# A change to a kernel

A Trainium2 kernel in raw Bass. Each change is traced through the code before it is run; then its result is given, and at the end why.

## The inputs

From the reference program:

~~~python
kernel_name = 'mk_perceiver_d2_seqx_r8_9b854c'
~~~

The reference program's inputs, by name, type and shape:

~~~text
x: float32 [128, 32, 128]
ctx_1024: float32 [128, 257, 128]
mask_1x1xSxS2_fk0: float32 [1, 1, 32, 257]
mask_BxS2_bk0: bool [128, 257]
L0_attn_w_qkv: float32 [128, 3072]
L0_attn_w_out: float32 [1024, 128]
L0_attn_b_out: float32 [128]
L0_ffn_ln1_weight: float32 [128]
L0_ffn_ln1_bias: float32 [128]
L0_ffn_ln2_weight: float32 [128]
L0_ffn_ln2_bias: float32 [128]
L0_ffn_qkv_weight: float32 [192, 128]
L0_ffn_proj_weight: float32 [128, 128]
L0_ffn_router_weight: float32 [128, 8]
L0_ffn_moe_w1: float32 [8, 128, 256]
L0_ffn_moe_w2: float32 [8, 256, 128]
L1_xattn_Wq: float32 [128, 128]
L1_xattn_Wk: float32 [128, 128]
L1_xattn_Wv: float32 [128, 128]
L1_xattn_Wo: float32 [128, 128]
L1_attn_norm_w: float32 [128]
L1_attn_Wq: float32 [128, 1024]
L1_attn_Wkv: float32 [128, 1024]
L1_attn_Wout: float32 [512, 128]
L1_attn_q_gamma: float32 [16, 64]
L1_attn_k_gamma: float32 [8, 64]
L1_ffn_w1s: float32 [128, 512]
L1_ffn_w2s: float32 [128, 512]
L1_ffn_w3s: float32 [512, 128]
L1_ffn_W1: float32 [8, 128, 512]
L1_ffn_W2: float32 [8, 128, 512]
L1_ffn_W3: float32 [8, 512, 128]
L1_ffn_Wg: float32 [128, 8]
~~~

## The kernel

This version passes the check below. Parts that the changes do not touch are left out, as marked.

~~~python
from contextlib import ExitStack
import numpy as np
import concourse.bass as bass
from concourse import mybir
ALU = mybir.AluOpType
ACT = mybir.ActivationFunctionType
F32 = mybir.dt.float32
U8 = mybir.dt.uint8
U32 = mybir.dt.uint32
AX = mybir.AxisListType.X
P = 128
B, S, D = 128, 32, 128
# ... lines 13 to 15 left out
JC = 86
NJ = 3
JR = 96
JP = NJ * JC
# ... lines 20 to 31 left out
def wait(eng, sem, value):
    if isinstance(value, int) and value <= 0:
        return
    eng.wait_ge(sem, value)
def wait_apart(eng, sem, value):
    wait(eng, sem, value)
    if not isinstance(value, int):
        eng.wait_ge(sem, 1)
# ... lines 40 to 50 left out
def warm_up(pe, k, bank, n):
    for _ in range(n):
        pe.matmul(bank[:, :], k.ident[:, :], k.X[:, 0:4, :], start=True, stop=True)
# ... lines 54 to 115 left out
        def sb(name, shape, dt=F32):
            return ctx.enter_context(nc.sbuf_tensor("glu_" + name, shape, dt))
        sems = []
        def sem(name):
            sems.append(ctx.enter_context(nc.semaphore("glu_" + name)))
            return sems[-1]
# ... lines 122 to 170 left out
            def transpose(t, slot):
                pe.wait_ge(normed, t + 1)
                wait(pe, xt_ready, t)
                pe.transpose(pX[:, 0:P], xn[slot % 2][:, :], k.ident[:, :]).then_inc(turned, 1)
# ... lines 175 to 272 left out
            def add(t, slot):
                dve.wait_ge(y_ready, t + 1)
                residual_tile(dve, k, t, pY[:, 0:D], added, 2 * t)
# ... lines 276 to 294 left out
def spread(ap, n):
    return ap.unsqueeze(2).broadcast_to([ap.shape[0], ap.shape[1], n])
def stage_linear_attention(nc, k, wqkv, wout, bout):
    H, DH = 16, 64
    HALF = 8
    W = HALF * DH
    NC = W // P
    SCALE = DH ** -0.5
    with ExitStack() as ctx:
        def sb(name, shape, dt=F32):
            return ctx.enter_context(nc.sbuf_tensor("lin_" + name, shape, dt))
        sems = []
        def sem(name):
            sems.append(ctx.enter_context(nc.semaphore("lin_" + name)))
            return sems[-1]
# ... lines 310 to 316 left out
        qT = [sb(f"q_T{i}", [P, NC, P]) for i in range(2)]
# ... lines 318 to 327 left out
        pQ, pK, pV, pQT = k.bank[0:4]
        pB = k.bank[4:8]
        OC, MC = slice(0, P), slice(P, 2 * P)
        pA, pX, pY = pB[0:2], pB[2], pB[3]
        weights = sem("weights_loaded")
# ... lines 333 to 335 left out
        q_made, k_made, v_made = sem("q_made"), sem("k_made"), sem("v_made")
# ... lines 337 to 340 left out
        v_copied = sem("v_copied")
# ... lines 342 to 356 left out
        def _(pe):
# ... lines 358 to 398 left out
            def o(t, h):
                u = unit(t, h)
                pe.wait_ge(v_copied, u + 1)
# ... lines 402 to 447 left out
        def _(act):
            def x_copy(t, slot):
                act.wait_ge(turned, t + 1)
                wait(act, v_made, 2 * (t - 2) + 2)
                act.activation(xT[slot][:, :], pX[:, MC], ACT.Copy).then_inc(xt_ready, 1)
            def o_copy(t, slot, h):
                act.wait_ge(o_made, unit(t, h) + 1)
                wait(act, y_made, t - 1)
                for b in range(BT):
                    act.activation(oT[slot][:, h, :, S * b:S * b + S], pB[b][:, OC].rearrange("p (c n) -> p c n", n=S),
                                   ACT.Copy).then_inc(o_copied, 1)
            def a_copy(t, h):
                u = unit(t, h)
                wait(act, o_made, u - 1)
                for half in range(2):
                    act.wait_ge(a_made, 2 * u + 1 + half)
                    act.activation(am[h][:, half::2, :], pA[half][:, MC].rearrange("p (g n) -> p g n", n=S),
                                   ACT.Copy).then_inc(a_copied, 1)
            def qt_copy(t, h):
# ... lines 467 to 469 left out
                act.activation(qT[h][:, :, :], pQT[:, :].rearrange("p (c n) -> p c n", n=P), ACT.Copy).then_inc(qt_copied, 1)
            def body(t, slot, first, last):
                if first:
                    x_copy(t, slot)
                for h in range(2):
# ... lines 475 to 482 left out
                    act.wait_ge(v_made, u + 1)
                    wait(act, o_made, u - 1)
                    act.activation(vs[h][:, :], pV[:, :], ACT.Copy, scale=SCALE).then_inc(v_copied, 1)
# ... lines 486 to 499 left out
        def _(pool):
            def k_norm(u, h):
                pool.wait_ge(krec, u + 1)
                k3 = ks[h][:, :, :].rearrange("p c (b n) -> p (c b) n", n=S)
                pool.tensor_tensor(k3, k3, spread(rk[h][:, :], S), ALU.mult).then_inc(knorm, 1)
# ... lines 505 to 521 left out
        def _(dve):
            def norm(t, slot):
                wait(dve, turned, t - 1)
                dve.tensor_scalar(xn[slot][:, :], k.X[:, t, :], k.MV[:, t, 0:1], k.RSTD[:, ts(t, 1)],
                                  ALU.subtract, ALU.mult).then_inc(normed, 1)
            def add(t):
                dve.wait_ge(y_made, t + 1)
                dve.wait_ge(biased, t + 1)
                residual_tile(dve, k, t, pY[:, MC], added, 2 * t)
            def k_sum(u, h):
                dve.wait_ge(kexp, u + 1)
                dve.tensor_reduce(kz[h][:, :], ks[h][:, :, :].rearrange("p c (b n) -> p (c b) n", n=S),
                                  AX, ALU.add).then_inc(ksum, 1)
# ... lines 535 to 537 left out
            def body(t, slot, first, last):
# ... lines 539 to 541 left out
                for h in range(2):
# ... lines 543 to 545 left out
                    dve.tensor_reduce(qm[h][:, :], q3, AX, ALU.max).then_inc(qmax, 1)
# ... lines 547 to 552 left out
                    dve.tensor_tensor(qs[h][:, :, :], q3, spread(qm[h][:, :], DH), ALU.subtract).then_inc(qshift, 1)
                    if h or not first:
                        k_sum(u - 1, 1 - h)
                    dve.wait_ge(k_made, u + 1)
                    k3 = pK[:, :].rearrange("p (c n) -> p c n", n=S)
                    dve.tensor_reduce(km[h][:, :], k3, AX, ALU.max).then_inc(kmax, 1)
# ... lines 559 to 562 left out
                    dve.tensor_tensor(ks[h][:, :, :].rearrange("p c (b n) -> p (c b) n", n=S), k3,
                                      spread(km[h][:, :], S), ALU.subtract).then_inc(kshift, 1)
                    dve.wait_ge(qexp, u + 1)
                    dve.tensor_reduce(qz[h][:, :], qs[h][:, :, :], AX, ALU.add).then_inc(qsum, 1)
# ... lines 567 to 574 left out
def stage_clamped_attention(nc, k, wq, wkv, wout, gamma, normw, causal):
    H, DH = 8, 64
    KH = 4
    NQ, NK = H * DH // P, KH * DH // P
    CLAMP = 50.0
    SCALE = DH ** -0.5
    V1 = DH + 1
    with ExitStack() as ctx:
        def sb(name, shape, dt=F32):
            return ctx.enter_context(nc.sbuf_tensor("gqa_" + name, shape, dt))
        sems = []
        def sem(name):
            sems.append(ctx.enter_context(nc.semaphore("gqa_" + name)))
            return sems[-1]
# ... lines 589 to 603 left out
        qk = [sb(f"qk_unit{i}", [P, (H + KH) * DH]) for i in range(2)]
        qT = [sb(f"q_T{i}", [P, NQ, P]) for i in range(2)]
        kT = [sb(f"k_T{i}", [P, NK, P]) for i in range(2)]
        va = [sb(f"v_ones{i}", [P, KH, V1]) for i in range(2)]
# ... lines 608 to 614 left out
        pQ, pKV, pT0, pT1 = k.bank[0:4]
        pS, pO = k.bank[4:6], k.bank[6:8]
# ... lines 617 to 619 left out
        weights = sem("weights_loaded")
# ... lines 621 to 624 left out
        copied, squared, v_copied = sem("qk_copied"), sem("squared"), sem("v_copied")
        ssum, smin, rnorm, scaled = sem("norm2_done"), sem("norm2_min_done"), sem("rnorm_done"), sem("qk_scaled")
        t_made, qt_copied, kt_copied = sem("qk_transposed"), sem("qT_copied"), sem("kT_copied")
        s_made, tanhed, exped, masked = sem("scores_made"), sem("tanh_done"), sem("exp_done"), sem("p_masked")
        pv_made, recip, onorm, osum = sem("pv_made"), sem("recip_done"), sem("o_normed"), sem("o_summed")
        ot_made, ot_copied, y_made = sem("o_transposed"), sem("oT_copied"), sem("y_made")
# ... lines 631 to 634 left out
        def ago(t, h, n):
            return (t - (n - h + 1) // 2, (h - n) % 2)
# ... lines 637 to 643 left out
        def _(pe):
            def x_transpose(t, slot):
                pe.wait_ge(normed, t + 1)
                wait(pe, tanhed, 2 * t - 2)
                pe.transpose(pS[0][:, XC], xn[slot][:, :], k.ident[:, :]).then_inc(turned, 1)
# ... lines 649 to 652 left out
            def kv(t, slot, h):
                wait(pe, v_copied, unit(t, h))
                pe.matmul(pKV[:, :], xT[slot][:, :], w_kv[:, h, :], start=True, stop=True).then_inc(kv_made, 1)
            def qk_transpose(t, h, turns):
                u = unit(t, h)
                pe.wait_ge(scaled, 2 * u + 2)
                wait(pe, qt_copied, u)
                wait(pe, kt_copied, u)
                wait(pe, ot_copied, turns)
# ... lines 662 to 665 left out
                m.then_inc(t_made, 1)
            def scores(t, h):
                u = unit(t, h)
                pe.wait_ge(qt_copied, u + 1)
                pe.wait_ge(kt_copied, u + 1)
                wait(pe, tanhed, u)
                pe.sem_inc(pe_waited, 1)
                for c in range(NK):
                    for part in range(2):
                        r = slice(DH * part, DH * part + DH)
                        for b in range(BT):
                            n = slice(S * b, S * b + S)
                            m = pe.matmul(pS[part][n, 2 * S * c:2 * S * c + 2 * S], kT[h][r, c, n],
                                          qT[h][r, 2 * c:2 * c + 2, n], start=True, stop=True)
                m.then_inc(s_made, 1)
            def pv(t, h):
                u = unit(t, h)
                pe.wait_ge(masked, u + 1)
                wait(pe, onorm, u)
                pe.sem_inc(pe_waited, 1)
                for part in range(2):
                    for i in range(4):
                        for b in range(BT):
                            n = slice(S * b, S * b + S)
                            m = pe.matmul(pO[part][n, i * V1:(i + 1) * V1], pm[h][n, 4 * part + i, :],
                                          va[h][n, 2 * (i // 2) + part, :], start=True, stop=True)
                m.then_inc(pv_made, 1)
            def o_transpose(t, slot, copies):
                pe.wait_ge(osum, 2 * t + 2)
                pe.wait_ge(qt_copied, copies)
                for c in range(2 * NK):
                    m = pe.transpose(pT0[:, c * P:(c + 1) * P], os_[slot][:, c // NK, 2 * (c % NK):2 * (c % NK) + 2, :],
                                     k.ident[:, :])
                m.then_inc(ot_made, 1)
            def y(t, slot, tanhs):
                pe.wait_ge(ot_copied, t + 1)
# ... lines 702 to 706 left out
            def body(t, slot, first, last):
# ... lines 708 to 711 left out
                third = not isinstance(t, int) or t >= 2
# ... lines 713 to 731 left out
                if last:
# ... lines 733 to 738 left out
                    pv(t, 1)
                    o_transpose(t, slot, u)
# ... lines 741 to 744 left out
        def _(act):
            def x_copy(t, slot):
                act.wait_ge(turned, t + 1)
                wait(act, kv_made, 2 * (t - 2) + 2)
                act.activation(xT[slot][:, :], pS[0][:, XC], ACT.Copy, scale=nw[:, 0:1]).then_inc(xt_ready, 1)
            def kt_copy(t, h):
                u = unit(t, h)
                act.wait_ge(t_made, u + 1)
                wait(act, s_made, u - 1)
                act.activation(kT[h][:, :, :], pT1[:, 0:NK * P].rearrange("p (c n) -> p c n", n=P),
                               ACT.Copy).then_inc(kt_copied, 1)
            def probs(t, h):
                u = unit(t, h)
                act.wait_ge(s_made, u + 1)
                act.activation(th[h][:, :, :], scores_both, ACT.Tanh, scale=1.0 / CLAMP).then_inc(tanhed, 1)
                act.wait_ge(tanhed, u + 1)
                wait(act, masked, u - 1)
                act.activation(ex[h][:, :, :], th[h][:, :, :].rearrange("p k (i q) -> p (k i) q", q=S), ACT.Exp,
                               scale=CLAMP * SCALE).then_inc(exped, 1)
            def o_copy(t, slot):
                act.wait_ge(ot_made, t + 1)
                wait(act, y_made, t - 1)
                act.activation(oT[slot][:, :], pT0[:, :], ACT.Copy).then_inc(ot_copied, 1)
            def body(t, slot, first, last):
# ... lines 769 to 771 left out
                third = not isinstance(t, int) or t >= 2
                for h in range(2):
                    u = unit(t, h)
                    act.wait_ge(q_made, u + 1)
                    wait(act, t_made, u - 1)
                    act.activation(qk[h][:, 0:H * DH], pQ[:, :], ACT.Copy).then_inc(copied, 1)
# ... lines 778 to 780 left out
                    act.activation(qk[h][:, H * DH:], pKV[:, 0:KH * DH], ACT.Copy).then_inc(copied, 1)
                    act.activation(sq[h][:, H * DH:], pKV[:, 0:KH * DH], ACT.Square).then_inc(squared, 1)
                    if h == 0 and third:
                        o_copy(t - 2, slot)
# ... lines 785 to 789 left out
                    act.activation(va[h][:, :, 0:DH], pKV[:, KH * DH:].rearrange("p (g d) -> p g d", d=DH),
                                   ACT.Copy).then_inc(v_copied, 1)
                    if h or not first:
                        kt_copy(*ago(t, h, 1))
                        probs(*ago(t, h, 1))
                if last:
                    o_copy(t - 1, 1 - slot)
                    kt_copy(t, 1)
                    probs(t, 1)
                    o_copy(t, slot)
            steps(act, NT, body)
        @block.gpsimd
        def _(pool):
            def o_sum(t, slot, h):
                u = unit(t, h)
                pool.wait_ge(onorm, u + 1)
                if h == 0:
                    wait(pool, ot_made, t - 1)
# ... lines 808 to 810 left out
            def p_mask(t, h):
# ... lines 812 to 814 left out
                pool.tensor_tensor(pm[h][:, :, :], ex[h][:, :, :], mask[:, :].unsqueeze(1).broadcast_to([P, H, S]),
                                   ALU.mult).then_inc(masked, 1)
            def body(t, slot, first, last):
                if first:
                    pool.wait_ge(weights, 96)
                    for i in range(2):
                        pool.memset(va[i][:, :, DH:V1], 1.0).then_inc(const_set, 1)
                    pool.memset(half_neg[:, :], -0.5).then_inc(const_set, 1)
                    pool.wait_ge(const_set, 3)
                for h in range(2):
                    u = unit(t, h)
                    if not first and not (h == 0 and isinstance(t, int) and t < 2):
                        o_sum(*((t - 1, 1 - slot, 0) if h else (t - 2, slot, 1)))
                    if not first:
                        p_mask(*ago(t, h, 2))
                    pool.wait_ge(smin, u + 1)
                    wait(pool, scaled, 2 * u - 2)
# ... lines 832 to 840 left out
        def _(dve):
            def norm(t, slot):
                wait(dve, turned, t - 1)
                dve.tensor_scalar(xn[slot][:, :], k.X[:, t, :], k.MV[:, t, 0:1], k.RSTD[:, ts(t, 1)],
                                  ALU.subtract, ALU.mult).then_inc(normed, 1)
            def scale(t, h):
# ... lines 847 to 849 left out
                q3 = qk[h][:, 0:H * DH].rearrange("p (g d) -> p g d", d=DH)
                k3 = qk[h][:, H * DH:].rearrange("p (g d) -> p g d", d=DH)
                dve.tensor_tensor(q3, q3, spread(rn[h][:, 0:H], DH), ALU.mult).then_inc(scaled, 1)
                dve.tensor_tensor(k3, k3, spread(rn[h][:, H:H + KH], DH), ALU.mult).then_inc(scaled, 1)
            def qt_copy(t, h):
                u = unit(t, h)
                dve.wait_ge(t_made, u + 1)
                wait(dve, s_made, u - 1)
                dve.tensor_tensor(qT[h][:, :, :], pT0[:, 0:NQ * P].rearrange("p (c n) -> p c n", n=P),
                                  spread(gqk[:, h, :], P), ALU.mult).then_inc(qt_copied, 1)
            def o_norm(t, h):
                u = unit(t, h)
                dve.wait_ge(pv_made, u + 1)
                dve.reciprocal(rs[h][:, :, :], out_both[:, :, :, DH]).then_inc(recip, 1)
                dve.wait_ge(recip, u + 1)
                wait(dve, osum, u - 1)
                dve.tensor_tensor(on[h][:, :, :, :], out_both[:, :, :, 0:DH],
                                  rs[h][:, :, :].unsqueeze(3).broadcast_to([P, 2, 4, DH]), ALU.mult).then_inc(onorm, 1)
            def add(t):
                dve.wait_ge(y_made, t + 1)
                residual_tile(dve, k, t, pS[1][:, YC], added, 2 * t)
            def body(t, slot, first, last):
                third = not isinstance(t, int) or t >= 2
                if first:
# ... lines 874 to 877 left out
                    for i in range(2):
                        dve.tensor_tensor(gqk[:, i, :].rearrange("p (c g) -> p c g", g=2),
                                          gsc[:, i, 0:NQ].rearrange("p (c g) -> p c g", g=2),
                                          spread(gsc[:, i, NQ:NQ + NK], 2), ALU.mult).then_inc(gamma_done, 1)
                    dve.wait_ge(gamma_done, 3)
                    norm(t, slot)
                for h in range(2):
# ... lines 885 to 887 left out
                    if h or not first:
                        scale(*ago(t, h, 1))
                    dve.wait_ge(squared, 2 * u + 2)
                    dve.tensor_reduce(ss[h][:, :], sq[h][:, :].rearrange("p (g d) -> p g d", d=DH), AX,
# ... lines 892 to 895 left out
                    if h and third:
                        add(t - 2)
                    if h or not first:
                        qt_copy(*ago(t, h, 1))
                    if not first:
                        o_norm(*ago(t, h, 2))
                if last:
                    scale(t, 1)
                    qt_copy(t, 1)
                    o_norm(t, 0)
                    add(t - 1)
                    o_norm(t, 1)
                    add(t)
            steps(dve, NT, body)
def stage_hidden(nc, k):
    with ExitStack() as ctx:
# ... lines 912 to 915 left out
        def _(dve):
            def norm(t):
                dve.tensor_scalar(k.HID[:, t, :], k.X[:, t, :], k.MV[:, t, 0:1], k.RSTD[:, ts(t, 1)],
                                  ALU.subtract, ALU.mult).then_inc(normed, 1)
# ... lines 920 to 927 left out
def stage_norm_transpose(nc, k, name, src, affine, router=None):
    with ExitStack() as ctx:
        def sb(nm, shape, dt=F32):
            return ctx.enter_context(nc.sbuf_tensor(f"{name}_{nm}", shape, dt))
        def sem(nm):
            return k.semaphore(f"{name}_{nm}")
# ... lines 934 to 937 left out
        pT, pL = k.bank[0:2], k.bank[2:4]
        loads = [(wb[:, :], affine)] if affine is not None else []
        loads += [(wr[:, :], router)] if router is not None else []
        weights = sem("weights_loaded")
# ... lines 942 to 951 left out
        def _(pe):
# ... lines 953 to 956 left out
            def body(t, slot, first, last):
# ... lines 958 to 961 left out
                pe.transpose(pT[slot][:, 0:P], xn[slot][:, :], k.ident[:, :]).then_inc(turned, 1)
# ... lines 963 to 969 left out
        def _(act):
            def body(t, slot, first, last):
# ... lines 972 to 977 left out
                if affine is not None:
                    act.activation(xT[slot][:, :], pT[slot][:, 0:P], ACT.Identity, bias=wb[:, 1:2],
                                   scale=wb[:, 0:1]).then_inc(copied, 1)
                else:
                    act.activation(xT[slot][:, :], pT[slot][:, 0:P], ACT.Copy).then_inc(copied, 1)
            steps(act, NT, body)
        @block.gpsimd
        def _(pool):
            def body(t, slot, first, last):
                wait_apart(pool, copied, t + 1)
                pool.tensor_copy(k.LT[:, t, :], xT[slot][:, :]).then_inc(kept, 1)
            steps(pool, NT, body)
        @block.vector
        def _(dve):
            def norm(t, slot):
                wait(dve, turned, t - 1)
                dve.tensor_scalar(xn[slot][:, :], src[:, t, :], k.MV[:, t, 0:1], k.RSTD[:, ts(t, 1)],
                                  ALU.subtract, ALU.mult).then_inc(normed, 1)
            def keep_logits(t, slot):
                wait_apart(dve, l_made, t + 1)
                dve.tensor_copy(k.LG[:, t, :], pL[slot][:, 0:8]).then_inc(l_copied, 1)
            def body(t, slot, first, last):
                if first:
                    norm(t, slot)
                if not last:
                    norm(t + 1, 1 - slot)
                if router is not None and not first:
                    keep_logits(t - 1, 1 - slot)
                if router is not None and last:
                    keep_logits(t, slot)
            steps(dve, NT, body)
def stage_batch_attention(nc, k, wq, wkr, wv, head_diag, causal_add):
    G, QH, HD = 4, 4, 8
    V1 = HD + 1
    SCALE = HD ** -0.5
    with ExitStack() as ctx:
        def sb(name, shape, dt=F32):
            return ctx.enter_context(nc.sbuf_tensor("bat_" + name, shape, dt))
        sems = []
        def sem(name):
# ... lines 1018 to 1027 stand in the diff
        mx = [sb(f"max{g}", [P, QH]) for g in range(G)]
# ... lines 1029 to 1051 stand in the diff
                             (cadd[:, :], causal_add)):
                sp.dma_start(dst, src).then_inc(weights, 16)
            sp.wait_ge(weights, 80)
        @block.tensor
        def _(pe):
# ... lines 1057 to 1081 stand in the diff
                for i in range(QH):
                    o = (g * QH + i) * V1
# ... lines 1084 to 1188 stand in the diff
                dve.reciprocal(rs[:, :], o3[:, :, HD]).then_inc(recip, 1)
                dve.wait_ge(recip, s + 1)
                wait(dve, ot_made, s)
                dve.tensor_tensor(ao[:, :, :], o3[:, :, 0:HD], spread(rs[:, :], HD), ALU.mult).then_inc(o_normed, 1)
# ... lines 1193 to 1211 stand in the diff
def stage_projection(nc, k, wproj):
    with ExitStack() as ctx:
        def sb(name, shape, dt=F32):
            return ctx.enter_context(nc.sbuf_tensor("prj_" + name, shape, dt))
        def sem(name):
            return k.semaphore("prj_" + name)
        w = sb("w", [P, D])
        at = [sb(f"o_T{i}", [P, P]) for i in range(2)]
        pY = k.bank[0:2]
        weights, staged, made, chain, summed = (sem(n) for n in (
            "weights_loaded", "o_staged", "made", "chain", "x_summed"))
        block = ctx.enter_context(nc.Block())
        @block.sync
        def _(sp):
            sp.dma_start(w[:, :], wproj).then_inc(weights, 16)
            sp.wait_ge(weights, 16)
        @block.scalar
        def _(act):
            def body(t, slot, first, last):
                wait_apart(act, made, t - 1)
                act.activation(at[slot][:, :], k.AT[:, t, :], ACT.Copy).then_inc(staged, 1)
            steps(act, NT, body)
        @block.tensor
        def _(pe):
            def body(t, slot, first, last):
                if first:
                    pe.wait_ge(weights, 16)
                pe.wait_ge(staged, t + 1)
                wait(pe, chain, 2 * (t - 2) + 1)
                pe.matmul(pY[slot][:, 0:D], at[slot][:, :], w[:, :], start=True, stop=True).then_inc(made, 1)
            steps(pe, NT, body)
        @block.vector
        def _(dve):
            def body(t, slot, first, last):
                dve.wait_ge(made, t + 1)
                dve.tensor_tensor(k.HID[:, t, :], k.HID[:, t, :], pY[slot][:, 0:D], ALU.add).then_inc(chain, 1)
                wait_apart(dve, chain, 2 * t + 1)
# ... lines 1249 to 1256 left out
def first_of(dve, link, tmp, onehot, values, top, down):
    link(dve.tensor_tensor(tmp, values, spread(top, 8), ALU.is_equal))
    link(dve.tensor_tensor(tmp, tmp, down.unsqueeze(1).broadcast_to([P, NT, 8]), ALU.mult))
    link(dve.tensor_reduce(top, tmp, AX, ALU.max))
    link(dve.tensor_tensor(onehot, tmp, spread(top, 8), ALU.is_equal))
def stage_route_two(nc, k, earlier, countdown):
    E = 8
    CAP = -(-(B * S * 2 * 5) // (E * 4))
    with ExitStack() as ctx:
        def sb(name, shape, dt=F32):
            return ctx.enter_context(nc.sbuf_tensor("top2_" + name, shape, dt))
        def sem(name):
            return k.semaphore("top2_" + name)
# ... lines 1270 to 1275 left out
        pR, pC = k.bank[0], k.bank[1]
        weights, ones_set, chain, exped, sel_ready, ranked = (sem(n) for n in (
            "weights_loaded", "ones_set", "chain", "exp_done", "selected_ready", "ranks_made"))
# ... lines 1279 to 1286 left out
        def _(pool):
            pool.memset(ones[:, :], 1.0).then_inc(ones_set, 1)
# ... lines 1289 to 1293 left out
        def _(pe):
            pe.wait_ge(weights, 32)
            pe.wait_ge(ones_set, 1)
# ... lines 1297 to 1300 left out
        def _(dve):
# ... lines 1302 to 1307 left out
            link(dve.tensor_reduce(top[:, :], k.LG[:, :, :], AX, ALU.max))
            dve.tensor_tensor(pr[:, :, :], k.LG[:, :, :], spread(top[:, :], E), ALU.subtract).then_inc(shifted, 1)
            dve.wait_ge(exped, 1)
            link(dve.tensor_reduce(tot[:, :], pr[:, :, :], AX, ALU.add))
            link(dve.reciprocal(tot[:, :], tot[:, :]))
            link(dve.tensor_tensor(pr[:, :, :], pr[:, :, :], spread(tot[:, :], E), ALU.mult))
            link(dve.tensor_reduce(top[:, :], pr[:, :, :], AX, ALU.max))
# ... lines 1315 to 1318 left out
            link(dve.tensor_reduce(top2[:, :], k.COMB[:, :, :], AX, ALU.max))
# ... lines 1320 to 1324 left out
            link(dve.tensor_tensor(pr[:, :, :], pr[:, :, :], spread(tot[:, :], E), ALU.mult))
# ... lines 1326 to 1333 left out
            link(dve.tensor_tensor(tmp[:, :, :], acc[a][:, :, :], pC[:, 0:NT * E].rearrange("p (t e) -> p t e", e=E),
                                   ALU.subtract))
# ... lines 1336 to 1339 left out
def stage_experts_two(nc, k, w1d, w2d):
# ... lines 1341 to 1344 left out
    with ExitStack() as ctx:
        def sb(name, shape, dt=F32):
            return ctx.enter_context(nc.sbuf_tensor("moe_" + name, shape, dt))
        sems = []
        def sem(name):
            sems.append(ctx.enter_context(nc.semaphore("moe_" + name)))
            return sems[-1]
# ... lines 1352 to 1354 left out
        pH = (k.bank[0:2], k.bank[2:4])
        pY = k.bank[4:6]
        weights = sem("weights_loaded")
# ... lines 1358 to 1424 left out
def stage_route_one(nc, k, earlier, countdown, counts):
    E = 8
    with ExitStack() as ctx:
        def sb(name, shape, dt=F32):
            return ctx.enter_context(nc.sbuf_tensor("top1_" + name, shape, dt))
        def sem(name):
            return k.semaphore("top1_" + name)
# ... lines 1432 to 1439 left out
        pR, pC = k.bank[0], k.bank[1]
        weights, chain, ones_set, sel_ready, ranked, rows = (sem(n) for n in (
            "weights_loaded", "chain", "ones_set", "selected_ready", "ranks_made", "rows_normed"))
# ... lines 1443 to 1450 left out
        def _(pool):
            pool.memset(ones[:, :], 1.0).then_inc(ones_set, 1)
            for t in range(NT):
                pool.tensor_scalar(k.XN[:, t, :], k.X[:, t, :], k.MV[:, t, 0:1], k.RSTD[:, t:t + 1],
                                   ALU.subtract, ALU.mult).then_inc(rows, 1)
        @block.tensor
        def _(pe):
            pe.wait_ge(weights, 48)
            pe.wait_ge(ones_set, 1)
# ... lines 1460 to 1463 left out
        def _(dve):
# ... lines 1465 to 1470 left out
            link(dve.tensor_reduce(top[:, :], k.LG[:, :, :], AX, ALU.max))
# ... lines 1472 to 1483 left out
            link(dve.tensor_tensor(full[:, :, :], spread(need[:, :], NT),
                                   at[:, 0:NT].unsqueeze(1).broadcast_to([P, E, NT]), ALU.is_gt))
            link(dve.tensor_reduce(ends[0][:, :], full[:, :, :], AX, ALU.add))
# ... lines 1487 to 1505 left out
def stage_shared_expert(nc, k, w1d, w2d, w3d, expert_weights, xs):
# ... lines 1507 to 1510 left out
    with ExitStack() as ctx:
        def sb(name, shape, dt=F32):
            return ctx.enter_context(nc.sbuf_tensor("glx_" + name, shape, dt))
        sems = []
        def sem(name):
            sems.append(ctx.enter_context(nc.semaphore("glx_" + name)))
            return sems[-1]
# ... lines 1518 to 1523 left out
        weights = sem("weights_loaded")
# ... lines 1525 to 1614 left out
            def add(b, par, e):
                ye = E * b + e
                dve.wait_ge(y_made, NF * ye + NF)
                for i in range(TB):
                    t = b * TB + i
                    y = pY[(par + e) % 2][:, i * D:(i + 1) * D]
                    if e:
                        dve.wait_ge(added, TB * (ye - 1) + i + 1)
                    if e < E - 1:
                        dve.scalar_tensor_tensor(out=k.X[:, t, :], in0=y, scalar=k.COMB[:, t, e:e + 1],
                                                 in1=k.X[:, t, :], op0=ALU.mult, op1=ALU.add).then_inc(added, 1)
                    else:
                        dve.tensor_tensor(k.X[:, t, :], k.X[:, t, :], y, ALU.add).then_inc(added, 1)
# ... lines 1628 to 1639 left out
def stage_slot_tiles(nc, k, w1, w2, w3, xs, ys):
# ... lines 1641 to 1643 left out
    with ExitStack() as ctx:
        def sb(name, shape, dt=F32):
            return ctx.enter_context(nc.sbuf_tensor("slt_" + name, shape, dt))
        sems = []
        def sem(name):
            sems.append(ctx.enter_context(nc.semaphore("slt_" + name)))
            return sems[-1]
# ... lines 1651 to 1654 left out
        pT, pA, pB, pG, pY = k.bank[0:2], k.bank[2:4], k.bank[4:6], k.bank[6], k.bank[7]
# ... lines 1656 to 1681 left out
        def _(pe):
            def expert(t):
                return pe.value_load(k.TE[0:1, ts(t, 1)], min_val=0, max_val=7)
            def transpose(t, slot):
                pe.wait_ge(landed[slot], 16 * (t // WAYS + 1) if isinstance(t, int) else
                           16 * ((t - slot) // WAYS + 1))
                wait(pe, xt_ready, t - 1)
                pe.transpose(pT[slot % 2][:, 0:P], xr[slot][:, :], k.ident[:, :]).then_inc(turned, 1)
# ... lines 1690 to 1727 left out
        def _(act):
            def x_copy(t, slot):
                act.wait_ge(turned, t + 1)
                wait(act, h_made, 2 * (t - 1))
                act.activation(xT[slot % 2][:, :], pT[slot % 2][:, 0:P], ACT.Copy).then_inc(xt_ready, 1)
            def y_copy(t, slot):
# ... lines 1734 to 1736 left out
                act.activation(yo[slot % 2][:, :], pY[:, 0:D], ACT.Copy).then_inc(y_copied, 1)
# ... lines 1738 to 1783 left out
def stage_cross_attention(nc, k, d):
    G, QH, HD = 4, 4, 8
    PADDED = 1e9
    with ExitStack() as ctx:
        def sb(name, shape, dt=F32):
            return ctx.enter_context(nc.sbuf_tensor("xat_" + name, shape, dt))
        sems = []
        def sem(name):
            sems.append(ctx.enter_context(nc.semaphore("xat_" + name)))
            return sems[-1]
# ... lines 1794 to 1797 left out
        hdiag = sb("head_in_group", [P, QH])
# ... lines 1799 to 1812 left out
        va = [sb(f"v{i}", [JC, NJ, P]) for i in range(2)]
        sx = [[sb(f"scores{i}_{g}", [P, JP]) for g in range(G)] for i in range(2)]
# ... lines 1815 to 1820 left out
        pS, pK, ring = k.bank[0:4], k.bank[4], k.bank[5:8]
        RC, OC = slice(0, P), slice(P, 2 * P)
        weights, const_set, wo_ready = sem("weights_loaded"), sem("constants_set"), sem("w_out_masked")
# ... lines 1824 to 1829 left out
        k_made, k_ready = sem("k_made"), sem("k_ready")
        v_made, v_copied = sem("v_made"), sem("v_copied")
        s_made, s_masked, s_exp = sem("scores_made"), sem("scores_masked"), sem("exp_done")
        t_made, pa_copied, pd_copied = sem("p_transposed"), sem("pT_copied_by_act"), sem("pT_copied_by_dve")
# ... lines 1834 to 1844 left out
        def ago(t, slot, j, n):
            return (t, slot, j - n) if j >= n else (t - 1, 1 - slot, j - n + BT)
# ... lines 1847 to 1849 left out
        def _(sp):
            for dst, name in loads:
                sp.dma_start(dst[tuple(slice(None) for _ in dst.shape)], d["xat_" + name]).then_inc(weights, 16)
# ... lines 1853 to 1861 left out
        def _(pe):
            def scores(t, slot, j):
                u = BT * t + j
                pe.wait_ge(k_ready, 2 * u + 2)
                pe.wait_ge(q_spread, t + 1)
                wait(pe, s_masked, G * u)
                for part, keys in enumerate((kc, ks)):
                    for g in range(G):
                        r = slice(32 * g, 32 * g + 32)
                        m = pe.matmul(pS[g][:, 0:J], qb[slot][r, part, j, :, :], keys[j % 2][r, :],
                                      start=(part == 0), stop=(part == 1))
                        if part:
                            m.then_inc(s_made, 1)
# ... lines 1875 to 1915 left out
            def p_transpose(t, slot, j, g, at):
                n = G * (BT * t + j) + g
                pe.wait_ge(s_exp, n + 1)
                dst = unit_bank(*at)
                for c in range(NJ):
                    m = pe.transpose(dst[0:JC, c * P:(c + 1) * P], sx[j % 2][g][:, c * JC:(c + 1) * JC], k.ident[:, :])
                m.then_inc(t_made, 1)
# ... lines 1923 to 1997 left out
        def _(act):
# ... lines 1999 to 2002 left out
            def v_copy(t, slot, j, at):
                u = BT * t + j
                act.wait_ge(v_made, u + 1)
                wait(act, no_made, u - 1)
                act.activation(va[j % 2][:, :, :], unit_bank(*at)[0:JC, 0:NJ * P].rearrange("p (c f) -> p c f", f=P),
                               ACT.Copy).then_inc(v_copied, 1)
            def exp(t, slot, j, g):
                u = BT * t + j
                act.wait_ge(s_masked, G * u + g + 1)
                if g == 0:
                    wait(act, recip, u - 1)
                act.activation(sx[j % 2][g][:, 0:J], sx[j % 2][g][:, 0:J], ACT.Exp, bias=mn[j % 2][g][:, 0:1], scale=-1.0,
                               accum_out=sm[j % 2][:, g:g + 1]).then_inc(s_exp, 1)
# ... lines 2016 to 2021 left out
            def t_copy(t, slot, j, g, at):
                u = BT * t + j
                act.wait_ge(t_made, G * u + g + 1)
                wait(act, no_made, u - 1)
                act.activation(pt[j % 2][g][:, :], unit_bank(*at)[0:JC, 0:NJ * P], ACT.Copy).then_inc(pa_copied, 1)
# ... lines 2027 to 2104 left out
        def _(dve):
# ... lines 2106 to 2130 left out
            def t_copy(t, slot, j, g, at):
                u = BT * t + j
                dve.wait_ge(t_made, G * u + g + 1)
                wait(dve, no_made, u - 1)
                dve.tensor_copy(pt[j % 2][g][:, :], unit_bank(*at)[0:JC, 0:NJ * P]).then_inc(pd_copied, 1)
# ... lines 2136 to 2145 left out
            def add(t, at):
                dve.wait_ge(y_made, t + 1)
                residual_tile(dve, k, t, unit_bank(*at)[:, 0:P], added, 2 * t)
# ... lines 2149 to 2192 left out
        def sb(name, shape, dt=F32):
            return ctx.enter_context(nc.sbuf_tensor(name, shape, dt))
        k.psum = ctx.enter_context(nc.psum_tensor("bank", [P, 8, 512], F32))
        k.bank = [k.psum[:, i, :] for i in range(8)]
# ... lines 2197 to 2203 left out
        k.ident = sb("ident", [P, P])
# ... lines 2205 to 2327 left out
~~~

## The check

Each version is built for the chip and then run in the instruction-level simulator with its race detector on. The run must end, and the outputs must be finite and agree with the reference within bounds. A version can fail by a data race, a semaphore race, a deadlock, NaN or inf, wrong values, a read of memory that it has not written, or a refusal by the build. The simulator fills memory that was never written with NaN and refuses most reads of bytes that still belong to an earlier tile.

## Change 1, to the kernel above

~~~diff
--- before.py
+++ after.py
@@ -1018,10 +1018,10 @@
             sems.append(ctx.enter_context(nc.semaphore("bat_" + name)))
             return sems[-1]
         w_q, w_k, w_v = sb("w_q", [P, P]), sb("w_k", [P, P]), sb("w_v", [P, G * HD])
-        hdiag = sb("head_diag", [P, QH])
+        hdiag, hscaled = sb("head_diag", [P, QH]), sb("head_diag_scaled", [P, QH])
         cadd = sb("causal_add", [P, P])
         ls = [sb(f"ln_s{i}", [P, P]) for i in range(2)]
-        qT = [sb(f"q_T{i}", [P, G, P]) for i in range(2)]
+        qk = [sb(f"qk_T{i}", [P, 2, P]) for i in range(2)]
         kb = [sb(f"k_blocks{i}", [P, QH, P]) for i in range(2)]
         va = [sb(f"v_ones{i}", [P, G, V1]) for i in range(2)]
         sx = [sb(f"scores{g}", [P, QH, P]) for g in range(G)]
@@ -1029,23 +1029,21 @@
         pt = [sb(f"p_T{g}", [P, QH * P]) for g in range(G)]
         rs = sb("rsum", [P, G * QH])
         ao = sb("o", [P, G * QH, HD])
-        pF, pK, pS0, pS1, pT0, pT1, pO, pM = k.bank
-        pS, pT = (pS0, pS1), (pT0, pT1)
+        pS, pT, pO, pF = k.bank[0:4], k.bank[4:6], k.bank[6], k.bank[7]
+        QKC, VC, MC = slice(0, 2 * P), slice(2 * P, 2 * P + G * HD), slice(3 * P, 4 * P)
         ALLT = k.LT[:, :, :].rearrange("p t (b s) -> p (t b) s", s=S)
         ALLA = k.AT[:, :, :].rearrange("p t (b s) -> p (t b) s", s=S)
-        weights, ones_set = sem("weights_loaded"), sem("ones_set")
-        staged = sem("ln_staged")
-        k_made, v_made = sem("k_made"), sem("v_made")
-        q_copied, v_copied, k_spread = sem("q_copied"), sem("v_copied"), sem("k_spread")
+        weights, ones_set, scaled = sem("weights_loaded"), sem("ones_set"), sem("head_diag_scaled")
+        staged, f_made = sem("ln_staged"), sem("qkv_made")
+        qk_copied, v_copied, k_spread = sem("qk_copied"), sem("v_copied"), sem("k_spread")
         s_made, s_added, s_max, s_shifted, s_exp = (sem(n) for n in (
             "scores_made", "scores_masked", "max_done", "scores_shifted", "exp_done"))
         t_made, t_copied, pv_made = sem("p_transposed"), sem("pT_copied"), sem("pv_made")
         recip, o_normed, ot_made, ot_copied = sem("recip_done"), sem("o_normed"), sem("o_transposed"), sem("oT_copied")
         ctx.callback(clear_semaphores, nc, sems)
         block = ctx.enter_context(nc.Block())
-        def ago(s, g, n):
-            d = g - n
-            return (s + d // G, d % G, G * s + d)
+        def third(s):
+            return not isinstance(s, int) or s >= 2
         @block.sync
         def _(sp):
             for dst, src in ((w_q[:, :], wq), (w_k[:, :], wkr), (w_v[:, :], wv), (hdiag[:, :], head_diag),
@@ -1057,25 +1055,26 @@
             def front(s, slot):
                 pe.wait_ge(staged, s + 1)
                 wait(pe, v_copied, s)
+                wait(pe, ot_copied, s - 2)
                 pe.matmul(pF[:, 0:P], w_q[:, :], ls[slot][:, :], start=True, stop=True)
-                pe.matmul(pF[:, P:P + G * HD], ls[slot][:, :], w_v[:, :], start=True, stop=True).then_inc(v_made, 1)
-                wait(pe, k_spread, s)
-                pe.matmul(pK[:, 0:P], w_k[:, :], ls[slot][:, :], start=True, stop=True).then_inc(k_made, 1)
-            def scores(s, slot, g):
+                pe.matmul(pF[:, P:2 * P], w_k[:, :], ls[slot][:, :], start=True, stop=True)
+                pe.matmul(pF[:, VC], ls[slot][:, :], w_v[:, :], start=True, stop=True).then_inc(f_made, 1)
+            def scores(s, slot):
+                pe.wait_ge(k_spread, s + 1)
+                wait(pe, s_added, G * s)
+                for g in range(G):
+                    r = slice(32 * g, 32 * g + 32)
+                    pe.matmul(pS[g][:, :], qk[slot][r, 0, :], kb[slot][r, :, :], start=True, stop=True)\
+                        .then_inc(s_made, 1)
+            def p_transpose(s, g):
                 n = G * s + g
-                pe.wait_ge(q_copied, G * (s + 1))
-                pe.wait_ge(k_spread, s + 1)
-                wait(pe, s_added, n - 1)
-                pe.matmul(pS[g % 2][:, :], qT[slot][:, g, :], kb[slot][:, :, :], start=True, stop=True)\
-                    .then_inc(s_made, 1)
-            def p_transpose(g, n):
                 pe.wait_ge(s_exp, n + 1)
                 wait(pe, t_copied, n - 1)
                 for i in range(QH):
                     m = pe.transpose(pT[g % 2][:, i * P:(i + 1) * P], sx[g][:, i, :], k.ident[:, :])
                 m.then_inc(t_made, 1)
-            def pv(s, g, n, slot):
-                pe.wait_ge(t_copied, n + 1)
+            def pv(s, slot, g):
+                pe.wait_ge(t_copied, G * s + g + 1)
                 pe.wait_ge(v_copied, s + 1)
                 if g == 0:
                     wait(pe, o_normed, s)
@@ -1084,105 +1083,137 @@
                     m = pe.matmul(pO[:, o:o + V1], pt[g][:, i * P:(i + 1) * P], va[slot][:, g, :],
                                   start=True, stop=True)
                 m.then_inc(pv_made, 1)
-            def o_transpose(s):
+            def o_transpose(s, fronts):
                 pe.wait_ge(o_normed, s + 1)
                 wait(pe, ot_copied, s)
-                pe.transpose(pM[:, 0:P], ao[:, :, :], k.ident[:, :]).then_inc(ot_made, 1)
+                pe.wait_ge(v_copied, fronts)
+                pe.transpose(pF[:, MC], ao[:, :, :], k.ident[:, :]).then_inc(ot_made, 1)
             def body(s, slot, first, last):
                 if first:
-                    warm_up(pe, k, pM, 4)
+                    warm_up(pe, k, pO, 4)
                     pe.wait_ge(weights, 80)
-                    pe.wait_ge(ones_set, 4)
+                    pe.wait_ge(ones_set, 2)
                     front(s, slot)
-                for g in range(G):
-                    scores(s, slot, g)
-                    if first:
-                        warm_up(pe, k, pM, 2)
-                    if not (first and g < 2):
-                        _, g2, n2 = ago(s, g, 2)
-                        p_transpose(g2, n2)
-                    if not (first and g < 3):
-                        s3, g3, n3 = ago(s, g, 3)
-                        pv(s3, g3, n3, slot if g == 3 else 1 - slot)
-                    if g == 1 and not last:
-                        front(s + 1, 1 - slot)
-                    if g == 3 and not first:
-                        o_transpose(s - 1)
+                scores(s, slot)
+                if first:
+                    warm_up(pe, k, pO, 6)
+                else:
+                    pv(s - 1, 1 - slot, 0)
+                    if third(s):
+                        o_transpose(s - 2, s + 1)
+                    p_transpose(s - 1, 2)
+                    pv(s - 1, 1 - slot, 1)
+                if not last:
+                    front(s + 1, 1 - slot)
+                if not first:
+                    p_transpose(s - 1, 3)
+                    pv(s - 1, 1 - slot, 2)
+                p_transpose(s, 0)
+                if not first:
+                    pv(s - 1, 1 - slot, 3)
+                p_transpose(s, 1)
                 if last:
-                    for g in range(2, 4):
-                        p_transpose(g, G * s + g)
-                    for g in range(1, 4):
-                        pv(s, g, G * s + g, slot)
-                    o_transpose(s)
+                    pv(s, slot, 0)
+                    o_transpose(s - 1, s + 1)
+                    p_transpose(s, 2)
+                    pv(s, slot, 1)
+                    p_transpose(s, 3)
+                    pv(s, slot, 2)
+                    pv(s, slot, 3)
+                    o_transpose(s, s + 1)
             steps(pe, S, body)
         @block.scalar
         def _(act):
             def front(s, slot):
-                act.wait_ge(v_made, s + 1)
+                act.wait_ge(f_made, s + 1)
                 wait(act, s_made, G * (s - 1))
-                for g in range(G):
-                    r = slice(32 * g, 32 * g + 32)
-                    act.activation(qT[slot][r, g, :], pF[r, 0:P], ACT.Copy, scale=SCALE).then_inc(q_copied, 1)
+                wait(act, k_spread, s - 1)
+                act.activation(qk[slot][:, :, :], pF[:, QKC].rearrange("p (w n) -> p w n", n=P),
+                               ACT.Copy).then_inc(qk_copied, 1)
                 wait(act, pv_made, G * (s - 1))
-                act.activation(va[slot][:, :, 0:HD], pF[:, P:P + G * HD].rearrange("p (g d) -> p g d", d=HD),
+                act.activation(va[slot][:, :, 0:HD], pF[:, VC].rearrange("p (g d) -> p g d", d=HD),
                                ACT.Copy).then_inc(v_copied, 1)
-            def exp(g, n):
-                act.wait_ge(s_shifted, n + 1)
+            def exp(s, g):
+                act.wait_ge(s_shifted, G * s + g + 1)
                 act.activation(sx[g][:, :, :], sx[g][:, :, :], ACT.Exp).then_inc(s_exp, 1)
-            def t_copy(g, n):
+            def t_copy(s, g):
+                n = G * s + g
                 act.wait_ge(t_made, n + 1)
                 wait(act, pv_made, n - 3)
                 act.activation(pt[g][:, :], pT[g % 2][:, :], ACT.Copy).then_inc(t_copied, 1)
             def o_copy(s):
                 wait_apart(act, ot_made, s + 1)
-                act.activation(ALLA[:, :, s], pM[:, 0:P], ACT.Copy).then_inc(ot_copied, 1)
+                act.activation(ALLA[:, :, s], pF[:, MC], ACT.Copy).then_inc(ot_copied, 1)
             def body(s, slot, first, last):
                 if first:
-                    act.wait_ge(ones_set, 4)
+                    act.wait_ge(ones_set, 2)
                     front(s, slot)
-                for g in range(G):
-                    if not (first and g < 1):
-                        _, g1, n1 = ago(s, g, 1)
-                        exp(g1, n1)
-                    if not (first and g < 2):
-                        _, g2, n2 = ago(s, g, 2)
-                        t_copy(g2, n2)
-                    if g == 2 and not last:
-                        front(s + 1, 1 - slot)
-                    if g == 3 and not first:
-                        o_copy(s - 1)
+                else:
+                    t_copy(s - 1, 1)
+                    exp(s - 1, 2)
+                    exp(s - 1, 3)
+                    if third(s):
+                        o_copy(s - 2)
+                    t_copy(s - 1, 2)
+                exp(s, 0)
+                if not last:
+                    front(s + 1, 1 - slot)
+                if not first:
+                    t_copy(s - 1, 3)
+                exp(s, 1)
+                t_copy(s, 0)
                 if last:
-                    exp(3, G * s + 3)
-                    t_copy(2, G * s + 2)
-                    t_copy(3, G * s + 3)
+                    t_copy(s, 1)
+                    exp(s, 2)
+                    exp(s, 3)
+                    o_copy(s - 1)
+                    t_copy(s, 2)
+                    t_copy(s, 3)
                     o_copy(s)
             steps(act, S, body)
         @block.gpsimd
         def _(pool):
             def stage(s, slot):
-                wait_apart(pool, k_made, s - 1)
+                wait_apart(pool, f_made, s - 1)
                 pool.tensor_copy(ls[slot][:, :], ALLT[:, :, s]).then_inc(staged, 1)
+            def spread_k(s, slot):
+                pool.wait_ge(qk_copied, s + 1)
+                wait(pool, s_made, G * (s - 1))
+                pool.tensor_tensor(kb[slot][:, :, :], qk[slot][:, 1, :].unsqueeze(1).broadcast_to([P, QH, P]),
+                                   spread(hscaled[:, :], P), ALU.mult).then_inc(k_spread, 1)
+            def shift(s, g):
+                pool.wait_ge(s_max, G * s + g + 1)
+                pool.tensor_tensor(sx[g][:, :, :], sx[g][:, :, :], spread(mx[g][:, :], P),
+                                   ALU.subtract).then_inc(s_shifted, 1)
             def body(s, slot, first, last):
                 if first:
+                    stage(s, slot)
                     for i in range(2):
                         pool.memset(va[i][:, :, HD:V1], 1.0).then_inc(ones_set, 1)
-                        pool.memset(qT[i][:, :, :], 0.0).then_inc(ones_set, 1)
-                    stage(s, slot)
-                for g in range(G):
-                    n = G * s + g
-                    pool.wait_ge(s_max, n + 1)
-                    pool.tensor_tensor(sx[g][:, :, :], sx[g][:, :, :], spread(mx[g][:, :], P),
-                                       ALU.subtract).then_inc(s_shifted, 1)
-                    if g == 0 and not last:
-                        stage(s + 1, 1 - slot)
+                    pool.wait_ge(weights, 80)
+                    pool.tensor_scalar(hscaled[:, :], hdiag[:, :], SCALE, 0.0, ALU.mult, ALU.add).then_inc(scaled, 1)
+                    pool.wait_ge(scaled, 1)
+                    spread_k(s, slot)
+                if not last:
+                    stage(s + 1, 1 - slot)
+                shift(s, 0)
+                shift(s, 1)
+                if not last:
+                    spread_k(s + 1, 1 - slot)
+                shift(s, 2)
+                shift(s, 3)
             steps(pool, S, body)
         @block.vector
         def _(dve):
-            def spread_k(s, slot):
-                dve.wait_ge(k_made, s + 1)
-                wait(dve, s_made, G * (s - 1))
-                dve.tensor_tensor(kb[slot][:, :, :], pK[:, 0:P].unsqueeze(1).broadcast_to([P, QH, P]),
-                                  spread(hdiag[:, :], P), ALU.mult).then_inc(k_spread, 1)
+            def add(s, g):
+                n = G * s + g
+                dve.wait_ge(s_made, n + 1)
+                wait(dve, t_made, n - 3)
+                dve.tensor_tensor(sx[g][:, :, :], pS[g][:, :].rearrange("p (i n) -> p i n", n=P),
+                                  cadd[:, :].unsqueeze(1).broadcast_to([P, QH, P]), ALU.add).then_inc(s_added, 1)
+            def largest(s, g):
+                dve.wait_ge(s_added, G * s + g + 1)
+                dve.tensor_reduce(mx[g][:, :], sx[g][:, :, :], AX, ALU.max).then_inc(s_max, 1)
             def o_norm(s):
                 dve.wait_ge(pv_made, G * s + G)
                 o3 = pO[:, 0:G * QH * V1].rearrange("p (g d) -> p g d", d=V1)
@@ -1193,19 +1224,16 @@
             def body(s, slot, first, last):
                 if first:
                     dve.wait_ge(weights, 80)
-                    spread_k(s, slot)
-                for g in range(G):
-                    n = G * s + g
-                    dve.wait_ge(s_made, n + 1)
-                    wait(dve, t_made, n - 3)
-                    dve.tensor_tensor(sx[g][:, :, :], pS[g % 2][:, :].rearrange("p (i n) -> p i n", n=P),
-                                      cadd[:, :].unsqueeze(1).broadcast_to([P, QH, P]), ALU.add).then_inc(s_added, 1)
-                    dve.wait_ge(s_added, n + 1)
-                    dve.tensor_reduce(mx[g][:, :], sx[g][:, :, :], AX, ALU.max).then_inc(s_max, 1)
-                    if g == 2 and not first:
-                        o_norm(s - 1)
-                    if g == 2 and not last:
-                        spread_k(s + 1, 1 - slot)
+                add(s, 0)
+                largest(s, 0)
+                add(s, 1)
+                largest(s, 1)
+                add(s, 2)
+                add(s, 3)
+                largest(s, 2)
+                largest(s, 3)
+                if not first:
+                    o_norm(s - 1)
                 if last:
                     o_norm(s)
             steps(dve, S, body)
~~~

### Trace

1. Hunks in order.
 - Tiles: adds `hscaled` [P, QH]; `qT` [P, G, P] becomes `qk` [P, 2, P].
 - Banks: `pS` = banks 0..3, `pT` = 4..5, `pO` = 6, `pF` = 7, with columns QKC 0..255, VC 256..287, MC 384..511. Semaphores `scaled`, `f_made` and `qk_copied` replace `k_made`, `v_made` and `q_copied`.
 - PE: `front` makes q, k and v in one bank; `scores` makes four K=32 matmuls; `pv`, `p_transpose` and `o_transpose` are re-indexed; `body` is reordered.
 - ACT: one `qk` copy, one `va` copy, and a new order of `exp`, `t_copy`, `o_copy` and `front`.
 - Pool: `spread_k` moves here, along with the scaled head diagonal.
 - DVE: `add`, `largest` and `o_norm`.

2. Is the arithmetic preserved? Before, q of group g was copied with SCALE into its own 32 partitions, zeros elsewhere, and contracted over 128. Now `qk[slot][r, 0, :]` and `kb[slot][r, :, :]` contract over rows 32g..32g+31 only, and SCALE arrives through `pool.tensor_scalar(hscaled[:, :], hdiag[:, :], SCALE, 0.0, ALU.mult, ALU.add)`. The dropped rows were multiplied by zero. The output is 4*128 = 512 fp32, exactly one bank. The values are equal up to rounding.

3. Are the four row tiles of `scores` allowed together? The Trainium skill's PSUM page says TensorE writes from different row tiles into one bank collide. Here g = 0..3 write `pS[g]`, four separate banks, so no pair shares one.

4. Who writes the new operands first? `hdiag` is loaded under `weights`, and Pool does `pool.wait_ge(weights, 80)` before reading it. `pool.wait_ge(scaled, 1)` separates `hscaled` from `spread_k`. Pool touches only SBUF (`qk`, `kb`, `sx`, `mx` and `hscaled` among others), which respects its lack of PSUM access. Two memsets give `ones_set` 2, matching both `wait_ge(ones_set, 2)` calls. `qk` is written on all 128 partitions, so the removed zero memset is not missed.

5. Can `pF` be written by PE while ACT reads it?
 - `front(s)` waits `v_copied` >= s, and on ACT that copy follows the qk copy of the same trip.
 - For MC, trip s issues `o_transpose(s - 2, s + 1)` before `front(s + 1)`. That front waits `ot_copied` >= s-1, which is the completion of `o_copy(s - 2)`.
 - `o_transpose` itself waits `v_copied` >= s+1, so `front(s)` has been copied out.
 - In the tail, `o_transpose(s, s + 1)` waits `ot_copied` >= s, so the preceding copy is done.
 The bank is guarded in both directions. The matmuls sharing it are each single, started and stopped, so cleared bits harm no partial sum.

6. Trip 0 by hand.
 - PE: front(0), scores(0), warm-up, front(1), p_transpose(0,0), p_transpose(0,1).
 - ACT: front(0), exp(0,0), front(1), exp(0,1), t_copy(0,0).
 - Pool: stage(0), spread_k(0), stage(1), shift(0,0), shift(0,1), spread_k(1), shift(0,2), shift(0,3).
 - DVE: adds and maxima for g = 0..3.
 front(0) raises `f_made` to 1, ACT raises `qk_copied` and `v_copied` to 1, and Pool raises `k_spread` to 1. scores(0) makes `s_made` 4. front(1) has `staged` 2 and `v_copied` 1. ACT's front(1) has waits of 0 on `s_made`, `k_spread` and `pv_made`, so it proceeds. Trip 0 drains with `s_exp` 2, `t_made` 2 and `t_copied` 1.

7. Trip 1, PE: scores(1) needs `k_spread` 2 and `s_added` 4, both available. The rest is pv(0,0), p_transpose(0,2), pv(0,1), front(2), p_transpose(0,3), pv(0,2), p_transpose(1,0), pv(0,3), p_transpose(1,1). `third(1)` is false for an integer trip, so no o_transpose is issued.
 Trip 1, ACT: t_copy(0,1), exp(0,2), exp(0,3), t_copy(0,2), exp(1,0), front(2), t_copy(0,3), exp(1,1), t_copy(1,0).
 The early part goes through:
 - t_copy(0,1) raises `t_copied` to 2 and the exps raise `s_exp` to 4.
 - p_transpose(0,2) needs `s_exp` 3 and `t_copied` 1; t_copy(0,2) then makes `t_copied` 3.
 - exp(1,0) needs shift(1,0), which follows largest(1,0). add(1,0) needs `s_made` 5, from scores(1), and `t_made` 1, so it runs, and Pool's stage(2) needs only `f_made` 1.

8. Does ACT's front(2) get past its waits?
 - `act.wait_ge(f_made, s + 1)` is 3, met once PE's front(2) runs; that needs `staged` 3 and `v_copied` 2, both reached.
 - `wait(act, s_made, G * (s - 1))` is 4, met.
 - `wait(act, k_spread, s - 1)` is 1, met, and the qk copy goes through.
 - Then `wait(act, pv_made, G * (s - 1))` with s = 2 asks for 4.
 `m.then_inc(pv_made, 1)` stands once per `pv` call, so 4 means that pv(0,3) has completed.

9. What does pv(0,3) need? `pe.wait_ge(t_copied, G * s + g + 1)` with s = 0, g = 3 asks for 4. The only increment of `t_copied` is in ACT's `t_copy`. The calls so far were (0,0), (0,1) and (0,2), giving 3, and the fourth is t_copy(0,3). In ACT's `body`, `front(s + 1, 1 - slot)` stands before `if not first: t_copy(s - 1, 3)`. ACT therefore holds front(2) at `pv_made` >= 4 while the copy that would permit it lies behind on the same in-order queue.

10. Could another path raise `pv_made` to 4? pv(0,0), pv(0,1) and pv(0,2) need `t_copied` 1, 2 and 3, and they give exactly 3. pv(1,0) lies in PE's next trip, behind pv(0,3). PE passes p_transpose(0,3) (`s_exp` 4, `t_copied` 2), pv(0,2), and p_transpose(1,0) (`s_exp` 5, `t_copied` 3), then stops at pv(0,3). The cycle is closed: ACT front(2) waits on pv(0,3), which waits on t_copy(0,3), which follows front(2).

11. Was the wait harmless in the old order? There ACT ran t_copy for the previous group 3 at g = 1, ahead of `front` at g == 2, so pv of that group could complete. The move of `front` ahead of `t_copy(s - 1, 3)` is what closes the cycle. The loop helper's lines are left out, but this cycle lies within trip 1 whether it is unrolled or peeled, and every later trip has the same form.

12. Remaining places, briefly. `add` waits `t_made` >= n-3, so the earlier transpose of `sx[g]` has completed. `mx[g]` is rewritten only after an `add` that is ordered behind the transpose, which follows the exp and, before it, the shift that reads `mx`. The warm-up matmuls write `pO` before any pv on the same queue. No race is visible before the stall.

13. Weighing: the arithmetic, banks and operands hold, and no unordered access is found in trips 0 and 1. The one finding does not depend on timing. Expected outcome: the batch-attention stage stops in trip 1, with ACT at `pv_made` >= 4 (value 3) and PE at `t_copied` >= 4 (value 3), and the run does not end.

Verdict before the run: it deadlocks (chance of passing: 2 in 100).

### Result

The version deadlocked.

~~~text
DeadlockException: Deadlock detected!
simulate(): machine quiescent with 12 timeline(s) still parked — deadlock:
  Core 0: PE waits for ACT, ACT waits for PE.
  The program has branches, so an instruction said to be still to come may never run.
  Core 0: PE is stuck at I-4106 (EventSemaphore, just before kernel.py:1083): bat_pT_copied (Sem185) is 3 and must be >= 4. ACT I-4498 (Activation, kernel.py:1143) would add 1, but comes 1 instruction after I-4496, where ACT is stuck; 20 more instructions would add to it.
  Core 0: ACT is stuck at I-4496 (Activation, kernel.py:1134): bat_pv_made (Sem186) is 3 and must be >= 4. PE I-4110 (Matmult, kernel.py:1083) would add 1, but comes 4 instructions after I-4106, where PE is stuck; 20 more instructions would add to it.
  Core 0: DVE is stuck at I-4858 (Reciprocal, kernel.py:122
~~~

## Trying a fix

Steps 8 to 10 found this fault. `bat_pT_copied` at 3 of 4 is the wait of pv(0,3), and `bat_pv_made` at 3 of 4 is the wait ahead of the `va` copy in ACT's front(2). The `va` wait must stay; ACT must issue `t_copy(s - 1, 3)` before `front(s + 1, 1 - slot)`.

~~~diff
--- before.py
+++ after.py
@@ -1157,8 +1157,8 @@
                     t_copy(s - 1, 2)
                 exp(s, 0)
+                if not first:
+                    t_copy(s - 1, 3)
                 if not last:
                     front(s + 1, 1 - slot)
-                if not first:
-                    t_copy(s - 1, 3)
                 exp(s, 1)
                 t_copy(s, 0)
~~~

PE's p_transpose(s-1,3) needs only exps and copies that ACT issued earlier, and PE's front(s+1) before it needs nothing from ACT's front(s+1). t_copy(s-1,3) then gives `t_copied` 4s, exp(s,0) lets p_transpose(s,0) pass, and pv(s-1,3) completes. Pool's `spread_k(s + 1, 1 - slot)` now also follows that copy, but all that the copy needs from Pool is issued before it. The remaining risk is a race or semaphore fault that the early stop hid. Chance of passing: 87 in 100.

The patched version passed the check.

The pass confirms that the moved copy ends the stall and that no race or further stall shows behind it, in the simulator only; the patched version was not run on a chip. The patch cures the fault. The try's statement that ACT must issue `t_copy(s - 1, 3)` before the whole of `front(s + 1, 1 - slot)` is stricter than the cycle requires. Only the `va` copy of that front waits on `pv_made`, so issuing `t_copy(s - 1, 3)` between the `qk` copy and the `va` copy would also break this cycle. As patched, the `qk` copy of the next front, and with it Pool's `spread_k`, also follows `t_copy(s - 1, 3)`. The rest of the change stands.

## Why change 1 failed

The deciding rule comes from the code: a wait cannot be met by an increment queued behind it on its own engine, directly or through another engine. Before the change, ACT issued the previous trip's last `t_copy` at g = 1 and `front` at g == 2, which kept this wait satisfiable. The Trainium skill's hang page lists unsatisfiable semaphore waits as a cause of kernel hangs, so a chip would hang too (not run).

The trace in hindsight. The forecast of a deadlock was right, and steps 8 to 10 decided it. One step overreaches. Step 11 says "every later trip has the same form"; the last trip issues no front for a next trip, because the call stands under `if not last:`, so the form holds only for trips before the last. Step 11 also touched on the left-out loop helper, without effect on the finding. The result settles that the stall comes in this stage; the pass of the patched version finds no race in the bank sharing of step 5, in the simulator only.

To carry over. When an instruction or its wait is moved ahead of other work on its engine, check whether each of its waits, followed through the other engine, needs an increment that now stands behind it on the same queue.
